# A change to a kernel

A Trainium2 kernel in raw Bass. Each change is traced through the code before it is run; then its result is given, and at the end why.

## The inputs

From the reference program:

~~~python
kernel_name = 'mk_macaron_d2_jaxref_r8_4ea749'
~~~

The reference program's inputs, by name, type and shape:

~~~text
L0_attn_x: float32 [8, 256, 128]
L0_attn_time_decay: float32 [128]
L0_attn_time_first: float32 [128]
L0_attn_W_tm: float32 [128, 384]
L0_attn_g1: float32 [128]
L0_attn_b1: float32 [128]
L0_attn_tmk: float32 [1, 1, 128]
L0_attn_tmv: float32 [1, 1, 128]
L0_attn_tmr: float32 [1, 1, 128]
L0_attn_W_cm: float32 [128, 512]
L0_attn_W_cp: float32 [512, 128]
L0_attn_g2: float32 [128]
L0_attn_b2: float32 [128]
L0_attn_cmk: float32 [1, 1, 128]
L0_attn_cmr: float32 [1, 1, 128]
L0_ffn_w_router: float32 [128, 8]
L0_ffn_fc1_w: float32 [8, 128, 256]
L0_ffn_fc2_w: float32 [8, 128, 128]
L0_ffn_gate_w: float32 [128, 256]
L0_ffn_up_w: float32 [128, 256]
L0_ffn_down_w: float32 [256, 128]
L1_attn_W_in: float32 [256, 128]
L1_attn_W_dt: float32 [16, 128]
L1_attn_b_dt: float32 [16]
L1_attn_W_B: float32 [1024, 128]
L1_attn_W_C: float32 [1024, 128]
L1_attn_W_out: float32 [128, 128]
L1_attn_A_log: float32 [16]
L1_ffn_w12: float32 [8, 256, 128]
L1_ffn_w3: float32 [8, 128, 128]
L1_ffn_shared_w1: float32 [512, 128]
L1_ffn_shared_w2: float32 [512, 128]
L1_ffn_shared_w3: float32 [128, 512]
L1_ffn_router_w: float32 [8, 128]
L1_ffn_expert_bias: float32 [8]
~~~

## The kernel

This version passes the check below. Parts that the changes do not touch are left out, as marked.

~~~python
from contextlib import ExitStack
import concourse.bass as bass
from concourse import mybir
ALU = mybir.AluOpType
ACT = mybir.ActivationFunctionType
AX = mybir.AxisListType
F32 = mybir.dt.float32
F32R = mybir.dt.float32r
BF16 = mybir.dt.bfloat16
U32 = mybir.dt.uint32
P = 128
BATCH, SEQ = 8, 256
# ... lines 13 to 15 left out
BLK = BT * P
# ... lines 17 to 20 left out
class Count:
    def __init__(self, sem):
        self.sem = sem
        self.base = 0
    def at(self, value):
        least = value if isinstance(value, int) else value.min_val
        assert least + self.base > 0
        return value + self.base
# ... lines 29 to 72 left out
def ffn_stream(nc, tag, counts, spare, sb, ps, x, xt, consts, kinds, gate_dram, norm, loads=(), splits=(), out_dram=None, entry=None, begun=0, tail=None, heads=None, opening=None):
# ... lines 74 to 91 left out
    c = counts
# ... lines 93 to 118 left out
    with ExitStack() as ctx:
# ... lines 120 to 383 left out
        def _(dve):
# ... lines 385 to 451 left out
            def add_out(n):
                after(dve, c["ot"], n + 1)
                xb = x[:, bass.ts(n % NBLK, BT)]
                nc.vector.scalar_tensor_tensor(out=xb, in0=ps_o[:].rearrange("p (j c) -> p j c", j=BT), scalar=0.5,
                                               in1=xb, op0=ALU.mult, op1=ALU.add).then_inc(c["out"].sem, 1)
            def body(n):
                U = kind(n).units
                for p in range(U):
# ... lines 460 to 464 left out
                    if p == 0 and n:
                        add_out(n - 1)
# ... lines 467 to 553 left out
            if tail:
                tail.add_out(dve, -1, BATCH - 1, last_bank)
# ... lines 556 to 558 left out
            add_out(BLOCKS - 1)
        @block.gpsimd
        def _(pool):
# ... lines 562 to 615 left out
            if opening:
                G.memset(consts["ident"][:], 0.0).then_inc(c["filled"].sem, 1)
                G.memset(consts["minus_half"][:], -0.5).then_inc(c["filled"].sem, 1)
                G.iota(rank[:], [[0, BT], [1, EXPERTS]], base=0, channel_multiplier=0,
                       allow_small_or_imprecise_dtypes=True).then_inc(c["filled"].sem, 1)
                pool.wait_ge(c["filled"].sem, c["filled"].at(3))
                G.affine_select(out=consts["ident"][:], in_=consts["ident"][:], compare_op=ALU.not_equal, fill=1.0, base=0,
# ... lines 623 to 678 left out
    for n in range(BLOCKS):
        for name in per:
            c[name].base += 1
        for name in ("a", "b", "sil", "p1", "hhi", "hlo", "down"):
            c[name].base += kind(n).units
        for name in ("gap", "g12") if kind(n).softmax else ("score",):
            c[name].base += 1
        for k in range(ROWS):
            c[f"row{k}"].base += 32
        c["stored"].base += 16
        c["prod"].base += EXPERTS
    if heads:
        for name in ("xn", "xt", "xhi", "xlo", "stats", "moments", "veps", "rstd"):
            c[name].base += 3
    if out_dram is not None:
        c["io"].base += 16 * NBLK
    if opening:
        c["filled"].base += 4
    c["raw_hi"].base += len(splits)
    c["raw_lo"].base += len(splits)
# ... lines 699 to 751 left out
def rwkv_phase(nc, counts, spare, sb, ps, x, xt, consts, w, v, entry, norm):
# ... lines 753 to 756 left out
    c = counts
    with ExitStack() as ctx:
# ... lines 759 to 770 left out
        kx, sq = tiles("kx", [P, BLK]), tiles("sq", [P, BLK])
# ... lines 772 to 790 left out
        def _(pe):
# ... lines 792 to 814 left out
            def turn_x2(m):
                h = m % 2
                pe.wait_ge(c["r_x2"].sem, c["r_x2"].at(m + 1))
                pe.wait_ge(c["r_g"].sem, c["r_g"].at(m + 1))
                for j in range(BT):
                    b, s = j // 2, j % 2
                    last = pe.transpose(key_bank(m)[:, bass.ts(j, P)], x2[h][:, b, 1 + s * P:1 + (s + 1) * P], ident[:])
                last.then_inc(c["r_t2"].sem, 1)
            def turn_z2(m):
                h = m % 2
                pe.wait_ge(c["r_tok2"].sem, c["r_tok2"].at(m + 1))
                pe.wait_ge(c["r_y"].sem, c["r_y"].at(m + 1))
                for j in range(BT):
                    last = pe.transpose(val_bank(m)[:, bass.ts(j, P)], ytok[m][:, j], ident[:])
                last.then_inc(c["r_t3"].sem, 1)
            def grow(n):
                m, j = n // GROWN, n % GROWN
                pe.wait_ge(c["r_zf2"].sem, c["r_zf2"].at(m + 1))
                if n >= 2:
                    pe.wait_ge(c["r_kx"].sem, c["r_kx"].at(n - 1))
                pe.matmul(kk_bank(n)[:], w["cm"][:, j], zf2[m % 2][:], start=True, stop=True).then_inc(c["r_kk"].sem, 1)
            def shrink(n):
                m, j = n // GROWN, n % GROWN
                pe.wait_ge(c["r_sq"].sem, c["r_sq"].at(n + 1))
                if j == 0 and m:
                    pe.wait_ge(c["r_out"].sem, c["r_out"].at(m))
                pe.matmul(grown[2][:], w["cp"][:, j], sq[n % 2][:], start=j == 0, stop=j == GROWN - 1).then_inc(c["r_vv"].sem, 1)
# ... lines 842 to 851 left out
                pe.wait_ge(c["xn"].sem, c["xn"].at(m + 1))
                pe.wait_ge(c["r_tr"].sem, c["r_tr"].at(NBLK))
                for j in range(BT):
                    last = pe.transpose(mixed[4][:, bass.ts(j, P)], norm["xn"][:, j], ident[:])
                last.then_inc(c["xt"].sem, 1)
            def idle(signal, m, count):
                pe.wait_ge(c[signal].sem, c[signal].at(m + 1))
                for j in range(count):
                    pe.transpose(grown[2][:, bass.ts(j % BT, P)], ident[:], ident[:])
            turn_in(1)
            mix_rec(0)
            mix_key(1)
            mix_val(0)
            mix_rec(1)
            mix_val(1)
            idle("r_th", 0, 12)
            idle("r_aa", 0, 12)
            idle("r_q2", 0, 12)
            turn_x2(0)
            idle("r_st2", 0, 14)
            idle("r_aa", 1, 14)
            turn_z2(0)
            turn_x2(1)
            turn_in(2)
            grow(0)
            grow(1)
            mix_key(2)
            grow(2)
            shrink(0)
            shrink(1)
            turn_z2(1)
            grow(3)
            mix_rec(2)
            turn_in(3)
            grow(4)
            shrink(2)
            mix_key(3)
            shrink(3)
            grow(5)
            mix_val(2)
            mix_val(3)
# ... lines 893 to 913 stand in the diff
            grow(12)
            grow(13)
            turn_out(2)
            grow(14)
            grow(15)
            shrink(12)
            shrink(13)
            shrink(14)
            shrink(15)
            head_turn(0)
            turn_out(3)
        @block.scalar
        def _(act):
            A = nc.scalar.activation
            def tokens(m, which):
                act.wait_ge(c["r_rs"].sem, c["r_rs"].at(m + 1))
                if m >= 2:
                    act.wait_ge(c["r_tt"].sem, c["r_tt"].at(m - 1))
                last = apply_norm(nc, x, entry, m, which)
                if which:
                    last.then_inc(c["r_tok"].sem, 1)
            def take_y(m):
                h = m % 2
                act.wait_ge(c["r_tt"].sem, c["r_tt"].at(m + 1))
                if m >= 2:
                    act.wait_ge(c["r_x2"].sem, c["r_x2"].at(m - 1))
                take_turned(nc, y0[h], key_bank(m)).then_inc(c["r_y0"].sem, 1)
            def take_z(m):
                h = m % 2
                act.wait_ge(c["r_tt"].sem, c["r_tt"].at(m + 1))
                if m >= 2:
                    act.wait_ge(c["r_x2"].sem, c["r_x2"].at(m - 1))
                A(zf[h][:], val_bank(m)[:], ACT.Identity, bias=v["b1"], scale=v["g1"]).then_inc(c["r_zf"].sem, 1)
            def decays(m):
                h = m % 2
                act.wait_ge(c["r_low"].sem, c["r_low"].at(m + 1))
                A(t1[h][:], t1[h][:], ACT.Exp)
                A(t2[h][:], t2[h][:], ACT.Exp, scale=-1.0).then_inc(c["r_d"].sem, 1)
            def logs(m):
                h = m % 2
                act.wait_ge(c["r_S"].sem, c["r_S"].at(m + 1))
                A(sums[h][:, 1:1 + BLK], sums[h][:, 1:1 + BLK], ACT.Ln).then_inc(c["r_ln"].sem, 1)
            def factors(m):
                h = m % 2
                act.wait_ge(c["r_low2"].sem, c["r_low2"].at(m + 1))
                A(t1[h][:], t1[h][:], ACT.Exp)
                A(t2[h][:], t2[h][:], ACT.Exp, scale=-1.0).then_inc(c["r_e"].sem, 1)
            def thresh(m):
                h = m % 2
                act.wait_ge(c["r_g2"].sem, c["r_g2"].at(m + 1))
                if m >= 2:
                    act.wait_ge(c["r_q2"].sem, c["r_q2"].at(m - 1))
                A(th[h][:], gam[h][:], ACT.Tanh, bias=v["nuwh"], scale=0.5).then_inc(c["r_th"].sem, 1)
            def receive(m):
                h = m % 2
                act.wait_ge(c["r_r"].sem, c["r_r"].at(m + 1))
                if m >= 2:
                    act.wait_ge(c["r_p"].sem, c["r_p"].at(m - 1))
                A(gate_of(m), mixed[4][:], ACT.Tanh, scale=0.5).then_inc(c["r_tr"].sem, 1)
            def shifted_k(m):
                h = m % 2
                act.wait_ge(c["r_wrap"].sem, c["r_wrap"].at(m + 1))
                if m >= 2:
                    act.wait_ge(c["r_kx"].sem, c["r_kx"].at(GROWN * (m - 1)))
                A(seqs(xpk[h][:]), prev(x2[h]), ACT.Copy, scale=v["omck"]).then_inc(c["r_xk"].sem, 1)
            def shifted_r(m):
                h = m % 2
                act.wait_ge(c["r_wrap"].sem, c["r_wrap"].at(m + 1))
                if m >= 2:
                    act.wait_ge(c["r_gate"].sem, c["r_gate"].at(m - 1))
                A(seqs(xpr[h][:]), prev(x2[h]), ACT.Copy, scale=v["omcr"]).then_inc(c["r_xr"].sem, 1)
            def tokens2(m):
                h = m % 2
                act.wait_ge(c["r_rs2"].sem, c["r_rs2"].at(m + 1))
                if m >= 2:
                    act.wait_ge(c["r_t3"].sem, c["r_t3"].at(m - 1))
                for j in range(BT):
                    last = A(ytok[m][:, j], key_bank(m)[:, bass.ts(j, P)], ACT.Identity, bias=rs[h][:, 3, j:j + 1],
                             scale=rs[h][:, 1, j:j + 1])
                last.then_inc(c["r_tok2"].sem, 1)
            def take_z2(m):
                h = m % 2
                act.wait_ge(c["r_t3"].sem, c["r_t3"].at(m + 1))
                if m >= 2:
                    act.wait_ge(c["r_kk"].sem, c["r_kk"].at(GROWN * (m - 1)))
                    act.wait_ge(c["r_rr"].sem, c["r_rr"].at(m - 1))
                A(zf2[h][:], val_bank(m)[:], ACT.Identity, bias=v["b2"], scale=v["g2"]).then_inc(c["r_zf2"].sem, 1)
            def receive2(m):
# ... lines 1002 to 1007 stand in the diff
            act.wait_ge(c["r_vec"].sem, c["r_vec"].at(1))
            take_y(1)
            take_z(1)
            decays(0)
            receive(0)
            logs(0)
            decays(1)
            factors(0)
            thresh(0)
            logs(1)
            receive(1)
            tokens(2, 0)
            thresh(1)
            factors(1)
            tokens(2, 1)
            tokens(3, 0)
            tokens2(0)
            shifted_k(0)
            take_z2(0)
            take_z(2)
            take_y(2)
            shifted_r(0)
            shifted_r(1)
            shifted_k(1)
            tokens2(1)
            decays(2)
            tokens(3, 1)
            take_z2(1)
            receive(2)
            receive2(0)
            take_z(3)
            take_y(3)
            logs(2)
            receive2(1)
            thresh(2)
            factors(2)
            decays(3)
# ... lines 1045 to 1061 stand in the diff
            V = nc.vector
            def measure(m):
                take_stats(nc, x, entry, m).then_inc(c["r_st"].sem, 1)
                dve.wait_ge(c["r_st"].sem, c["r_st"].at(m + 1))
                take_moments(nc, entry, m).then_inc(c["r_mom"].sem, 1)
            def running_max(m):
                h = m % 2
                dve.wait_ge(c["r_k"].sem, c["r_k"].at(m + 1))
                for b in range(NS):
                    last = V.tensor_tensor_scan(mx[h][:, b, 1:T1], v["w"].broadcast_to([P, SEQ]),
                                                seqs(key_bank(m)[:])[:, b], LOW, ALU.add, ALU.max)
                last.then_inc(c["r_M"].sem, 1)
            def lead(m):
                h = m % 2
                dve.wait_ge(c["r_M"].sem, c["r_M"].at(m + 1))
                if m >= 2:
                    dve.wait_ge(c["r_th"].sem, c["r_th"].at(m - 1))
                V.scalar_tensor_tensor(out=seqs(gam[h][:]), in0=prev(mx[h]), scalar=v["w"], in1=seqs(key_bank(m)[:]),
                                       op0=ALU.add, op1=ALU.subtract).then_inc(c["r_g"].sem, 1)
            def parts(m):
                h = m % 2
                dve.wait_ge(c["r_g"].sem, c["r_g"].at(m + 1))
                V.tensor_scalar(t1[h][:], gam[h][:], 0.0, None, ALU.min)
                V.tensor_scalar(t2[h][:], gam[h][:], 0.0, None, ALU.max).then_inc(c["r_low"].sem, 1)
            def total(m):
                h = m % 2
                dve.wait_ge(c["r_d"].sem, c["r_d"].at(m + 1))
                V.tensor_tensor_scan(sums[h][:, 1:1 + BLK], t1[h][:], t2[h][:], 0.0, ALU.mult, ALU.add).then_inc(c["r_S"].sem, 1)
            def lead2(m):
                h = m % 2
                dve.wait_ge(c["r_ln"].sem, c["r_ln"].at(m + 1))
                V.tensor_tensor(gam[h][:], gam[h][:], sums[h][:, 0:BLK], ALU.add).then_inc(c["r_g2"].sem, 1)
            def parts2(m):
                h = m % 2
                dve.wait_ge(c["r_g2"].sem, c["r_g2"].at(m + 1))
                V.tensor_scalar(t1[h][:], gam[h][:], 0.0, None, ALU.min)
                V.tensor_scalar(t2[h][:], gam[h][:], 0.0, None, ALU.max).then_inc(c["r_low2"].sem, 1)
            def numerator(m):
                h = m % 2
                dve.wait_ge(c["r_e"].sem, c["r_e"].at(m + 1))
                dve.wait_ge(c["r_v"].sem, c["r_v"].at(m + 1))
                V.tensor_tensor(t2[h][:], t2[h][:], val_bank(m)[:], ALU.mult).then_inc(c["r_ev"].sem, 1)
            def numerators(m):
                h = m % 2
                dve.wait_ge(c["r_ev"].sem, c["r_ev"].at(m + 1))
                V.tensor_tensor_scan(aa[h][:, 1:1 + BLK], t1[h][:], t2[h][:], 0.0, ALU.mult, ALU.add).then_inc(c["r_aa"].sem, 1)
            def apart(m):
                h = m % 2
                dve.wait_ge(c["r_aa"].sem, c["r_aa"].at(m + 1))
                V.tensor_tensor(t1[h][:], aa[h][:, 0:BLK], val_bank(m)[:], ALU.subtract).then_inc(c["r_q"].sem, 1)
            def blend(m):
                h = m % 2
                dve.wait_ge(c["r_q"].sem, c["r_q"].at(m + 1))
                dve.wait_ge(c["r_th"].sem, c["r_th"].at(m + 1))
                V.scalar_tensor_tensor(out=t1[h][:], in0=th[h][:], scalar=1.0, in1=t1[h][:], op0=ALU.add,
                                       op1=ALU.mult).then_inc(c["r_q2"].sem, 1)
# ... lines 1118 to 1120 left out
                V.scalar_tensor_tensor(out=t2[h][:], in0=t1[h][:], scalar=0.5, in1=val_bank(m)[:], op0=ALU.mult,
                                       op1=ALU.add).then_inc(c["r_y"].sem, 1)
            def received(m):
                h = m % 2
                dve.wait_ge(c["r_y"].sem, c["r_y"].at(m + 1))
                dve.wait_ge(c["r_tr"].sem, c["r_tr"].at(m + 1))
                V.scalar_tensor_tensor(out=t1[h][:], in0=gate_of(m), scalar=1.0, in1=t2[h][:], op0=ALU.add,
                                       op1=ALU.mult).then_inc(c["r_p"].sem, 1)
            def residual(m):
                h = m % 2
                dve.wait_ge(c["r_p"].sem, c["r_p"].at(m + 1))
                if m >= 2:
                    dve.wait_ge(c["r_ot"].sem, c["r_ot"].at(m - 1))
                V.scalar_tensor_tensor(out=mid(x2[h]), in0=seqs(t1[h][:]), scalar=0.5, in1=mid(y0[h]), op0=ALU.mult,
                                       op1=ALU.add).then_inc(c["r_x2"].sem, 1)
            def wrap(m):
                h = m % 2
                dve.wait_ge(c["r_x2"].sem, c["r_x2"].at(m + 1))
                V.tensor_copy(x2[h][:, :, 0:1], x2[h][:, :, SEQ:T1]).then_inc(c["r_wrap"].sem, 1)
            def measure2(m):
                h = m % 2
                dve.wait_ge(c["r_t2"].sem, c["r_t2"].at(m + 1))
                for j in range(BT):
                    last = V.bn_stats(stats[h][:, j], key_bank(m)[:, bass.ts(j, P)])
                last.then_inc(c["r_st2"].sem, 1)
                dve.wait_ge(c["r_st2"].sem, c["r_st2"].at(m + 1))
                for j in range(BT):
                    last = V.bn_aggr(mom[h][:, j], stats[h][:, j])
                last.then_inc(c["r_mom2"].sem, 1)
            def gate_in(m):
                h = m % 2
                dve.wait_ge(c["r_zf2"].sem, c["r_zf2"].at(m + 1))
                dve.wait_ge(c["r_xr"].sem, c["r_xr"].at(m + 1))
                V.scalar_tensor_tensor(out=xpr[h][:], in0=zf2[h][:], scalar=v["cmr"], in1=xpr[h][:], op0=ALU.mult,
                                       op1=ALU.add).then_inc(c["r_rr"].sem, 1)
            def shift(n):
                dve.wait_ge(c["r_kk"].sem, c["r_kk"].at(n + 1))
                dve.wait_ge(c["r_xk"].sem, c["r_xk"].at(n // GROWN + 1))
                if n >= 2:
                    dve.wait_ge(c["r_sq"].sem, c["r_sq"].at(n - 1))
                V.scalar_tensor_tensor(out=kx[n % 2][:], in0=kk_bank(n)[:], scalar=v["cmk"], in1=xpk[n // GROWN % 2][:],
# ... lines 1162 to 1167 stand in the diff
                                       op1=ALU.mult).then_inc(c["r_sq"].sem, 1)
            def gated(m):
                h = m % 2
                dve.wait_ge(c["r_vv"].sem, c["r_vv"].at(GROWN * (m + 1)))
                dve.wait_ge(c["r_tr2"].sem, c["r_tr2"].at(m + 1))
                if m >= 2:
                    dve.wait_ge(c["r_ot"].sem, c["r_ot"].at(m - 1))
                V.scalar_tensor_tensor(out=tg[h][:], in0=xpr[h][:], scalar=1.0, in1=grown[2][:], op0=ALU.add,
                                       op1=ALU.mult).then_inc(c["r_gate"].sem, 1)
            def add_out(m):
                dve.wait_ge(c["r_ot"].sem, c["r_ot"].at(m + 1))
                xb = x[:, bass.ts(m, BT)]
                V.tensor_tensor(xb, grown[2][:].rearrange("p (j c) -> p j c", j=BT), xb, ALU.add).then_inc(c["r_out"].sem, 1)
            def head_measure(m):
                if m:
                    dve.wait_ge(c["xn"].sem, c["xn"].at(m))
                dve.wait_ge(c["r_out"].sem, c["r_out"].at(m + 1))
                for j in range(BT):
                    last = V.bn_stats(norm["stats"][:, j], x[:, m * BT + j])
                last.then_inc(c["stats"].sem, 1)
                dve.wait_ge(c["stats"].sem, c["stats"].at(m + 1))
                for j in range(BT):
                    last = V.bn_aggr(norm["moments"][:, j], norm["stats"][:, j])
                last.then_inc(c["moments"].sem, 1)
            def head_normal(m):
                dve.wait_ge(c["rstd"].sem, c["rstd"].at(m + 1))
                for j in range(BT):
                    last = V.scalar_tensor_tensor(out=norm["xn"][:, j], in0=x[:, m * BT + j], scalar=norm["moments"][:, j, 0:1],
                                                  in1=norm["rstd"][:, j:j + 1].broadcast_to([P, P]), op0=ALU.subtract,
                                                  op1=ALU.mult)
                last.then_inc(c["xn"].sem, 1)
            def head_low(m):
                dve.wait_ge(c["xhi"].sem, c["xhi"].at(m + 1))
                some = bass.ts(m, BLK)
                V.tensor_tensor(xt[1][:, some], mixed[4][:], xt[0][:, some].bitcast(F32), ALU.subtract).then_inc(c["xlo"].sem, 1)
            dve.wait_ge(c["r_vec"].sem, c["r_vec"].at(1))
            for h in range(2):
                V.memset(mx[h][:, :, 0:1], LOW)
                V.memset(sums[h][:, 0:1], 0.0)
                V.memset(aa[h][:, 0:1], 0.0)
            running_max(0)
# ... lines 1209 to 1215 left out
            lead2(0)
            parts2(0)
            total(1)
            numerator(0)
            numerators(0)
            apart(0)
            blend(0)
            output(0)
            received(0)
            lead2(1)
            residual(0)
            parts2(1)
            measure2(0)
            numerator(1)
            numerators(1)
            apart(1)
            blend(1)
            wrap(0)
            output(1)
            received(1)
            residual(1)
            wrap(1)
            measure2(1)
            shift(0)
            shift(1)
            square(0)
            square(1)
            running_max(2)
            lead(2)
            parts(2)
            shift(2)
            gate_in(0)
            total(2)
            gate_in(1)
            shift(3)
            square(2)
            square(3)
            shift(4)
            square(4)
            lead2(2)
            running_max(3)
            parts2(2)
            lead(3)
            parts(3)
            numerator(2)
            numerators(2)
            total(3)
            gated(0)
# ... lines 1264 to 1297 stand in the diff
            shift(11)
            square(11)
            head_measure(0)
# ... lines 1301 to 1313 stand in the diff
            head_measure(1)
            head_low(0)
            add_out(3)
        @block.gpsimd
        def _(pool):
            G = nc.gpsimd
            half = consts["minus_half"]
            def scale(m):
                scale_norms(nc, pool, c, consts, entry, m)
            def scale2(m):
                r, mean, var = rs[m % 2], mom[m % 2][:, :, 0], mom[m % 2][:, :, 1]
                pool.wait_ge(c["r_mom2"].sem, c["r_mom2"].at(m + 1))
                G.tensor_scalar(r[:, 0], var, LN_EPS, None, ALU.add)
                G.tensor_scalar(r[:, 2], mean, -1.0, None, ALU.mult).then_inc(c["r_c3"].sem, 1)
                pool.wait_ge(c["r_c3"].sem, c["r_c3"].at(2 * m + 1))
                G.tensor_tensor(r[:, 1], r[:, 0], half[:, 0:BT], ALU.pow).then_inc(c["r_c3"].sem, 1)
                pool.wait_ge(c["r_c3"].sem, c["r_c3"].at(2 * m + 2))
                G.tensor_tensor(r[:, 3], r[:, 1], r[:, 2], ALU.mult).then_inc(c["r_rs2"].sem, 1)
            def head_scale(m):
                pool.wait_ge(c["moments"].sem, c["moments"].at(m + 1))
                G.tensor_scalar(norm["veps"][:], norm["moments"][:, :, 1], LN_EPS, None, ALU.add).then_inc(c["veps"].sem, 1)
                pool.wait_ge(c["veps"].sem, c["veps"].at(m + 1))
                G.tensor_tensor(norm["rstd"][:], norm["veps"][:], half[:, 0:BT], ALU.pow).then_inc(c["rstd"].sem, 1)
            scale(3)
            scale2(0)
            scale2(1)
            scale2(2)
            scale2(3)
# ... lines 1342 to 1347 stand in the diff
            c[name].base += once[name]
        else:
            c[name].base += per.get(name, 1) * NBLK
# ... lines 1351 to 1356 stand in the diff
              "m_out m_sl").split()
SPENT = (RWKV_SEMS + [None] * len(MAMBA_SEMS))[:len(MAMBA_SEMS)]
class MambaHead:
    def __init__(self, sb, nc, counts, w_dt, vec, u, xt, ident):
        self.nc, self.c, self.w_dt, self.vec, self.u, self.xt, self.ident = nc, counts, w_dt, vec, u, xt, ident
        self.exp_a = sb("mb_expa", [P, HEADS], F32)
        self.na = sb("mb_na", [P, TILES, HEADS], F32)
        self.grid = sb("mb_grid", [P, TILES, HEADS], F32)
        self.cut = sb("mb_cut", [P, 2, TILES * HEADS], F32)
        self.cut_p = [sb("mb_cut" + p, [P, 2, TILES * HEADS], F32R) for p in ("hi", "lo")]
        self.gt_f, self.le_f, self.later = (sb("mb_" + n, [P, P], F32) for n in ("gt_f", "le_f", "later"))
        self.gt, self.le = (sb("mb_" + n, [P, P], F32R) for n in ("gt", "le"))
        self.odd, self.even, self.minus_odd, self.minus_low = (sb("mb_" + n, [P, 1], F32)
                                                               for n in ("odd", "even", "minus_odd", "minus_low"))
        self.own = sb("mb_own", [P, 4], F32)
    def steps(self, pe, a, b, bank):
        for t in range(a, b):
            last = three_pass(pe, bank[:, t], [q[:, bass.ts(t, P)] for q in self.xt], self.w_dt, True, True)
        last.then_inc(self.c["m_pu"].sem, 1)
    def biased(self, a, b, steps):
        return self.nc.vector.tensor_tensor(self.u[:, a:b], steps, self.vec["b_dt"][:].unsqueeze(1).broadcast_to(
            [P, b - a, HEADS]), ALU.add)
    def minus_size(self, a, b):
        some = self.u[:, a:b]
        return self.nc.vector.scalar_tensor_tensor(out=self.na[:, a:b], in0=some, scalar=-1.0, in1=some, op0=ALU.mult,
                                                   op1=ALU.min)
    def softplus(self, act, part, a, b):
        c, A, some = self.c, self.nc.scalar.activation, self.na[:, a:b]
        act.wait_ge(c["m_na"].sem, c["m_na"].at(part + 1))
        if part == 0:
            A(self.exp_a[:], self.vec["a_log"][:], ACT.Exp)
        A(some, some, ACT.Exp).then_inc(c["m_ex"].sem, 1)
        act.wait_ge(c["m_ex"].sem, c["m_ex"].at(part + 1))
        A(some, some, ACT.Ln, bias=1.0).then_inc(c["m_ln"].sem, 1)
    def step_sizes(self, dve, part, a, b):
        c, V, u, na = self.c, self.nc.vector, self.u[:, a:b], self.na[:, a:b]
        dve.wait_ge(c["m_ln"].sem, c["m_ln"].at(part + 1))
        V.scalar_tensor_tensor(out=u, in0=u, scalar=0.0, in1=na, op0=ALU.max, op1=ALU.add).then_inc(c["m_dt"].sem, 1)
        dve.wait_ge(c["m_dt"].sem, c["m_dt"].at(part + 1))
        V.scalar_tensor_tensor(out=na, in0=u, scalar=-1.0, in1=self.exp_a[:].unsqueeze(1).broadcast_to([P, b - a, HEADS]),
                               op0=ALU.mult, op1=ALU.mult).then_inc(c["m_dA"].sem, 1)
# ... lines 1398 to 1402 left out
        cut, cut_hi, cut_lo = (t[:, :, a * HEADS:b * HEADS] for t in (self.cut, *self.cut_p))
# ... lines 1404 to 1414 left out
    def triangles(self, pool):
# ... lines 1416 to 1419 left out
        G.affine_select(out=self.gt_f[:], in_=self.gt_f[:], compare_op=ALU.is_gt, fill=0.0, base=0,
                        pattern=[[-1, P]], channel_multiplier=1)
        G.affine_select(out=self.le_f[:], in_=self.le_f[:], compare_op=ALU.is_ge, fill=0.0, base=0,
# ... lines 1423 to 1438 left out
class MambaTail:
    def __init__(self, sb, nc, counts, x, zs, w_out, ident):
        self.nc, self.c, self.x, self.zs, self.w_out, self.ident = nc, counts, x, zs, w_out, ident
# ... lines 1442 to 1488 left out
    def add_out(self, dve, m, seq, bank):
        c = self.c
        dve.wait_ge(c["m_ow"].sem, c["m_ow"].at(m + 1))
        xb = self.x[:, bass.ts(seq, 2)]
        self.nc.vector.tensor_tensor(xb, bank[:, 2:4], xb, ALU.add).then_inc(c["m_out"].sem, 1)
def mamba_phase(nc, counts, spare, sb, ps, x, xt, consts, w, keep, spent, norm, head, tail):
    c = counts
    credit = {"m_out": 1, "m_cap": 2, "m_yc": 1, "m_sl": 1}
    for name, k in credit.items():
        c[name].base += k
    GROUPS = HEADS // 4
    PIECES = (0, 2, 1, 3)
    with ExitStack() as ctx:
# ... lines 1502 to 1518 left out
        cut, cut_p = head.cut, head.cut_p
# ... lines 1520 to 1702 left out
        def _(act):
            A = nc.scalar.activation
# ... lines 1705 to 1710 left out
            def bend(m):
                act.wait_ge(c["m_sl"].sem, c["m_sl"].at(m))
                A(bent, zs[:, bass.ds(m * 2, 2)], ACT.Tanh).then_inc(c["m_th"].sem, 1)
# ... lines 1714 to 1716 left out
            def section(h, m, first=False, more=True, head=None, group=None):
                for q in range(GROUPS):
                    for t in range(2):
                        g = m * 8 + (2 * q + t)
                        act.wait_ge(c["m_cap"].sem, c["m_cap"].at(g + 1))
                        A(sm[q % 2][t][:], sm[q % 2][t][:], ACT.Exp).then_inc(c["m_E"].sem, 1)
# ... lines 1723 to 1746 left out
            def take_in(k):
# ... lines 1748 to 1750 left out
                A(zs[:, tiles2], ps_in[k % 2][:, :, P:2 * P], ACT.Copy, scale=0.5).then_inc(c["m_zs"].sem, 1)
# ... lines 1752 to 1758 left out
            def take_ends(part, a, b):
                act.wait_ge(c["m_sum"].sem, c["m_sum"].at(part + 1))
                A(ee[:, :, a:b], ps_sum[part][:, :, a:b], ACT.Exp).then_inc(c["m_ee"].sem, 1)
# ... lines 1762 to 1790 left out
        def _(dve):
# ... lines 1792 to 1861 left out
            def section(h, m, first=False, more=True, measured=None, head=None, group=None):
# ... lines 1863 to 1892 left out
                if not first:
                    tail.add_out(dve, m - 1, m - 1, ps_y)
# ... lines 1895 to 2002 left out
            pool.wait_ge(c["filled"].sem, c["filled"].at(4))
            section(0, 0, first=True)
            pool.wait_ge(c["m_grid"].sem, c["m_grid"].at(8))
            pool.wait_ge(c["m_ee"].sem, c["m_ee"].at(3))
            section(1, 1)
            section(0, 2)
            pool.wait_ge(c["m_grid"].sem, c["m_grid"].at(10))
            with pool.Fori(0, 2) as i:
                section(1, i * 2 + 3, measured=i)
                section(0, i * 2 + 4)
            section(1, BATCH - 1, more=False)
        @block.sync
        def _(sp):
            for name, k in credit.items():
                sp.sem_inc(c[name].sem, k)
    for name, k in {"m_mask": 1, "m_grid": 10, "m_cut": 2, "m_rest": 2, "m_wide": 2, "m_pu": 1, "m_first": 1, "m_C": 4, "m_H": 4, "m_T": 4,
                    "m_st": 1, "m_mom": 1, "m_c": 1, "m_rs": 1, "m_tok": 1, "m_t": 1, "m_xh": 1, "m_xl": 1, "m_pj": 8, "m_zs": 8,
                    "m_u": 7, "m_na": 2, "m_ex": 2, "m_ln": 2, "m_dt": 2, "m_dA": 2, "m_dh": 2, "m_dl": 2, "m_sum": 2, "m_ee": 3,
                    "filled": 4}.items():
        c[name].base += k
    for name, k in {"m_bc": 4, "m_bh": 4, "m_mv": 1, "m_D": 8, "m_E": 8, "m_cap": 8, "m_CB": 8, "m_off": 4, "m_read": 8,
                    "m_xp": 1, "m_xd": 1, "m_Y": 4, "m_yc": 1, "m_sel": 1, "m_yo": 1, "m_yb": 1, "m_yt": 1, "m_yT": 1,
                    "m_yh": 1, "m_yl": 1, "m_ow": 1, "m_out": 1, "m_th": 1, "m_sl": 1}.items():
        c[name].base += k * BATCH
def program(nc, a, out):
    with ExitStack() as ctx:
        def sb(name, shape, dt):
            return ctx.enter_context(nc.sbuf_tensor(name, shape, dt))
        def sem(name):
            return ctx.enter_context(nc.semaphore(name))
        x = sb("x", [P, TILES, P], F32)
        xt = [sb(f"xt_{s}", [P, TOKENS], F32R) for s in ("hi", "lo")]
        consts = {
            "ident": sb("ident", [P, P], F32),
            "iota8": sb("iota8", [P, BT, EXPERTS], F32),
            "minus_half": sb("minus_half", [P, TILES], F32),
        }
        bias = sb("bias", [P, EXPERTS], F32)
        norm = {"stats": sb("norm_stats", [P, BT, 6], F32), "moments": sb("norm_moments", [P, BT, 2], F32),
                "veps": sb("norm_veps", [P, BT], F32), "rstd": sb("norm_rstd", [P, BT], F32),
                "xn": sb("norm_xn", [P, BT, P], F32)}
        names = ("a b sil p1 hhi hlo prod row0 row1 row2 row3 store stored down route xn xt xhi xlo lg lgs lgt gth gates gt gts acc_s ot out "
# ... lines 2045 to 2050 stand in the diff
        gate_dram = nc.dram_tensor("gate_rows", (NBLK * EXPERTS * BT, P), F32, kind="Internal").ap()
        x_dram = a["L0_attn_x"].rearrange("b (h p) c -> p (b h) c", p=P)
        out_dram = out.rearrange("b (h p) c -> p (b h) c", p=P)
        def ffn_jobs(w, gate, up, down, e_up, e_down, router):
            S = w.shared
            jobs = [((S, 2, P), [(lambda r: r[:, :, 0], gate), (lambda r: r[:, :, 1], up)]) + tuple(t[:, 0:S] for t in w.up),
                    ((S, P), [(lambda r: r, down)]) + tuple(t[:, 0:S] for t in w.down)]
            for h in range(2):
                s = slice(S + 4 * h, S + 4 * h + 4)
                jobs.append(((4, 2, P), [(lambda r: r.rearrange("p e a c -> p e (a c)"), e_up[:, 4 * h:4 * h + 4])])
                            + tuple(t[:, s] for t in w.up))
            jobs.append(((EXPERTS, P), [(lambda r: r, e_down)]) + tuple(t[:, S:S + EXPERTS] for t in w.down))
            jobs.insert(2, ((EXPERTS,), [(lambda r: r, router)]) + tuple(t[:] for t in w.router))
            return jobs
        def ps(name, shape, dt):
            return nc.psum_tensor(name, shape, dt)
        def scoped(name, shape, dt):
            return nc.sbuf_tensor(name, shape, dt)
        def owned(scope):
            return lambda name, shape, dt: scope.enter_context(nc.sbuf_tensor(name, shape, dt))
        def whole(r):
            return r
        w1_jobs = ffn_jobs(
            w1, a["L1_ffn_shared_w1"].rearrange("d (s i) -> d s i", i=P), a["L1_ffn_shared_w2"].rearrange("d (s i) -> d s i", i=P),
            a["L1_ffn_shared_w3"].rearrange("(s i) c -> i s c", i=P), a["L1_ffn_w12"].rearrange("e d r -> d e r"),
            a["L1_ffn_w3"].rearrange("e r d -> r e d"), a["L1_ffn_router_w"])
        kept = {"xraw": sb("mb_xraw", [P, TILES, P], F32)}
        mb_vec = {"b_dt": sb("mb_bdt", [P, HEADS], F32), "a_log": sb("mb_alog", [P, HEADS], F32)}
        stage_a = kept["xraw"][:].rearrange("p t c -> p (t c)")
        stage_b = sb("mb_stage", [P, 3 * P + HEADS], F32)
        mb_raws = [stage_b[:, 0:2 * P], stage_b[:, 3 * P:3 * P + HEADS], stage_b[:, 2 * P:3 * P],
                   stage_a[:, 0:8 * P], stage_a[:, 8 * P:16 * P]]
        row = [P, HEADS]
        mb_sources = [a["L1_attn_W_in"], a["L1_attn_W_dt"], a["L1_attn_W_out"], a["L1_attn_W_B"], a["L1_attn_W_C"]]
        mb = RawWeights(None, counts, "mb", [(None, [(whole, source)], None, None) for source in mb_sources], [
            (mb_vec["b_dt"][:], a["L1_attn_b_dt"].rearrange("(q e) -> q e", q=1).broadcast_to(row)),
            (mb_vec["a_log"][:], a["L1_attn_A_log"].rearrange("(q e) -> q e", q=1).broadcast_to(row))], raws=mb_raws)
        layer0 = ctx.enter_context(ExitStack())
        w0 = FfnWeights(owned(layer0), "w0", 2)
        w0_jobs = ffn_jobs(
            w0, a["L0_ffn_gate_w"].rearrange("d (s i) -> d s i", i=P), a["L0_ffn_up_w"].rearrange("d (s i) -> d s i", i=P),
# ... lines 2092 to 2122 left out
        rw_set = RawWeights(None, counts, "rw", [
# ... lines 2124 to 2128 left out
        w1_set = RawWeights(owned(raw_scope), counts, "w1", w1_jobs, one_semaphore=False)
# ... lines 2130 to 2132 left out
        w0_set = RawWeights(None, counts, "w0", [w0_jobs[k] for k in (0, 2, 3, 1, 4, 5)], one_semaphore=False, raws=places)
        w1_set.arrived = [(count, total + used) for (count, total), (_, used) in zip(w1_set.arrived, w0_set.arrived)]
        def mamba_head():
            kept["u"] = stage_b[:, 0:TILES * HEADS].rearrange("p (t h) -> p t h", h=HEADS)
            return MambaHead(owned(ctx), nc, counts, mb_w["dt"], mb_vec, kept["u"], xt, consts["ident"])
        def mamba_stage(head):
            keep = owned(ctx)
            kept.update(zs=keep("mb_zs", [P, TILES, P], F32))
            tail = MambaTail(keep, nc, counts, x, kept["zs"], mb_w["out"], consts["ident"])
            mamba_phase(nc, counts, spare, scoped, ps, x, xt, consts, mb_w, kept, w0.down, norm, head, tail)
# ... lines 2143 to 2148 left out
        for k, stage in enumerate(STAGES):
# ... lines 2150 to 2153 left out
            if stage[:3] == "ffn" and (k == 0 or STAGES[k - 1][:3] != "ffn"):
# ... lines 2155 to 2159 left out
                ffn_stream(nc, f"p{k}", counts, spare, scoped, ps, x, xt, consts, [ffn_kind(n) for n in stages], gate_dram, norm,
# ... lines 2161 to 2165 left out
            if stage == "rwkv":
                rwkv_phase(nc, counts, spare, scoped, ps, x, xt, consts, rw, v, entry, norm)
                rwkv_scope.close()
        if STAGES[-1][:3] != "ffn":
            with nc.Block() as block:
                @block.sync
                def _(sp):
                    sp.dma_start(out_dram, x[:]).then_inc(counts["io"].sem, 16)
                    sp.wait_ge(counts["io"].sem, counts["io"].at(16))
# ... lines 2175 to 2200 left out
~~~

## The check

Each version is built for the chip and then run in the instruction-level simulator with its race detector on. The run must end, and the outputs must be finite and agree with the reference within bounds. A version can fail by a data race, a semaphore race, a deadlock, NaN or inf, wrong values, a read of memory that it has not written, or a refusal by the build. The simulator fills memory that was never written with NaN and refuses most reads of bytes that still belong to an earlier tile.

## Change 1, to the kernel above

~~~diff
--- before.py
+++ after.py
@@ -893,21 +893,21 @@
             mix_rec(3)
             turn_out(0)
             grow(6)
+            turn_x2(2)
+            shrink(4)
             grow(7)
-            shrink(4)
-            turn_x2(2)
             shrink(5)
             shrink(6)
+            turn_z2(2)
             shrink(7)
-            turn_z2(2)
+            grow(8)
+            grow(9)
             turn_out(1)
-            grow(8)
             turn_x2(3)
-            grow(9)
+            shrink(8)
+            shrink(9)
             grow(10)
-            shrink(8)
             grow(11)
-            shrink(9)
             turn_z2(3)
             shrink(10)
             shrink(11)
@@ -1002,6 +1002,13 @@
                 h = m % 2
                 act.wait_ge(c["r_rr"].sem, c["r_rr"].at(m + 1))
                 A(xpr[h][:], xpr[h][:], ACT.Tanh, scale=0.5).then_inc(c["r_tr2"].sem, 1)
+            def square(n):
+                act.wait_ge(c["r_kx"].sem, c["r_kx"].at(n + 1))
+                act.wait_ge(c["r_sq"].sem, c["r_sq"].at(n))
+                act.wait_ge(c["r_vv"].sem, c["r_vv"].at(n - 1))
+                A(kx[n % 2][:], kx[n % 2][:], ACT.Relu).then_inc(c["r_rect"].sem, 1)
+                act.wait_ge(c["r_rect"].sem, c["r_rect"].at(RECT.index(n) + 1))
+                A(sq[n % 2][:], kx[n % 2][:], ACT.Square).then_inc(c["r_sq"].sem, 1)
             def head_high(m):
                 act.wait_ge(c["xt"].sem, c["xt"].at(m + 1))
                 nc.scalar.copy(xt[0][:, bass.ts(m, BLK)], mixed[4][:]).then_inc(c["xhi"].sem, 1)
@@ -1045,17 +1052,21 @@
             logs(3)
             receive(3)
             thresh(3)
+            factors(3)
             shifted_k(2)
             shifted_r(2)
-            factors(3)
             tokens2(2)
             take_z2(2)
+            square(8)
+            square(9)
             tokens2(3)
             shifted_k(3)
             take_z2(3)
             shifted_r(3)
             receive2(2)
             receive2(3)
+            square(12)
+            square(14)
             head_high(0)
         @block.vector
         def _(dve):
@@ -1162,6 +1173,8 @@
                                        op0=ALU.mult, op1=ALU.add).then_inc(c["r_kx"].sem, 1)
             def square(n):
                 dve.wait_ge(c["r_kx"].sem, c["r_kx"].at(n + 1))
+                if n - 1 in RECT:
+                    dve.wait_ge(c["r_sq"].sem, c["r_sq"].at(n))
                 if n >= 2:
                     dve.wait_ge(c["r_vv"].sem, c["r_vv"].at(n - 1))
                 V.scalar_tensor_tensor(out=sq[n % 2][:], in0=kx[n % 2][:], scalar=0.0, in1=kx[n % 2][:], op0=ALU.max,
@@ -1264,34 +1277,32 @@
             apart(2)
             blend(2)
             output(2)
+            received(2)
+            residual(2)
+            add_out(0)
+            lead2(3)
+            parts2(3)
+            measure2(2)
+            wrap(2)
             shift(5)
             square(5)
             shift(6)
-            received(2)
-            add_out(0)
-            residual(2)
-            lead2(3)
-            wrap(2)
-            parts2(3)
-            measure2(2)
+            numerator(3)
+            numerators(3)
             square(6)
             shift(7)
+            apart(3)
             square(7)
-            numerator(3)
-            numerators(3)
+            blend(3)
+            shift(8)
             gated(1)
-            apart(3)
-            blend(3)
             output(3)
             received(3)
             residual(3)
-            shift(8)
-            square(8)
-            measure2(3)
             add_out(1)
             shift(9)
+            measure2(3)
             shift(10)
-            square(9)
             gate_in(2)
             square(10)
             wrap(3)
@@ -1301,13 +1312,11 @@
             gate_in(3)
             gated(2)
             shift(12)
-            square(12)
             shift(13)
             square(13)
             add_out(2)
             shift(14)
             shift(15)
-            square(14)
             square(15)
             head_normal(0)
             gated(3)
@@ -1342,6 +1351,7 @@
             head_scale(0)
             head_scale(1)
     per = {"r_kk": 4, "r_kx": 4, "r_sq": 4, "r_vv": 4, "r_c1": 2, "r_c3": 2}
+    c["r_rect"].base += len(RECT)
     once = {"r_prep": 1, "r_om": 1, "r_uw": 1, "r_vec": 1}
     for name in RWKV_SEMS:
         if name in once:
@@ -1351,6 +1361,7 @@
 RWKV_SEMS = ("r_st r_mom r_rs r_tok r_tt r_y0 r_zf r_k r_v r_r r_M r_g r_low r_d r_S r_ln r_g2 r_low2 r_e r_th r_tr r_ev r_aa "
              "r_q r_q2 r_y r_p r_x2 r_wrap r_t2 r_st2 r_mom2 r_rs2 r_tok2 r_t3 r_zf2 r_xk r_xr r_rr r_tr2 r_kk r_kx r_sq r_vv r_gate "
              "r_ot r_out r_prep r_om r_uw r_vec r_c1 r_c3").split()
+RECT = (8, 9, 12, 14)
 HEADS, STATE, HEAD_DIM = 16, 64, 8
 MAMBA_SEMS = ("m_pu m_first m_th m_st m_mom m_c m_rs m_tok m_t m_xh m_xl m_pj m_u m_na m_ex m_ln m_dt m_dA m_dh m_dl m_zs m_sum m_ee "
               "m_bc m_bh m_mask m_grid m_cut m_rest m_wide m_C m_H m_T m_mv m_D m_cap m_E m_CB m_off m_read m_xp m_xd m_Y m_yc m_sel m_yo m_yb m_yt m_yT m_yh m_yl m_ow "
@@ -2045,6 +2056,7 @@
                  "stats moments veps rstd score gap key top hot share g12 filled io raw0 raw1 raw2 raw3 raw4 raw5 raw_hi raw_lo x0 x1 x2 rw_raw w1_raw mb_raw").split()
         counts = {n: Count(sem("s_" + n)) for n in names}
         counts.update({n: Count(sem(n)) for n in RWKV_SEMS})
+        counts["r_rect"] = Count(sem("r_rect"))
         counts.update({n: counts[spent] if spent else Count(sem(n)) for n, spent in zip(MAMBA_SEMS, SPENT)})
         spare = {n: sem("spare_" + n) for n in ("pe", "act", "dve", "pool")}
         w1 = FfnWeights(sb, "w1", 4)
~~~

### Trace

1. Hunks in order.
 - PE: reorders `turn_x2(2)`, `turn_z2(2)`, `grow(7..11)` and `shrink(4..9)`. It touches `kk_bank`, `grown[2]`, `key_bank`, `val_bank`.
 - ACT: new `square(n)` (Relu in place on `kx`, Square into `sq`; `r_kx`, `r_sq`, `r_vv`, `r_rect`).
 - ACT order: `factors(3)` earlier; squares 8, 9, 12, 14 added.
 - DVE `square`: extra `r_sq` wait if `n - 1 in RECT`.
 - DVE order: `received(2)`, `residual(2)`, `add_out(0)`, `measure2(2)` and `wrap(2)` come earlier, block 3 work is interleaved, four squares are removed.
 - `r_rect` base, `RECT`, and the new semaphore.

2. Squares run. DVE has 0..7, 10, 11, 13, 15; ACT has 8, 9, 12, 14. All sixteen occur once, so `r_sq` still grows by `per` 4 × NBLK = 16.

3. Can two engines increment `r_sq` out of order? ACT waits `r_sq` at n: 8, 9, 12, 14. DVE waits at 10, 13 and 15 because 9, 12 and 14 are in `RECT`; square 11 follows 10 on the strict FIFO DVE queue. Every increment follows the previous one, so `shrink(8)` waiting for 9 can only mean square 8. Closed by the two `r_sq` waits.

4. `r_rect`: indices 0..3 give waits 1..4, all incremented by ACT alone; base grows by 4. It is outside `RWKV_SEMS`, so the `SPENT` pairing is unchanged. Relu to Square is a same-engine read after write, and the `r_rect` wait orders it.

5. Buffers of ACT square 8. `kx[0]` is written by `shift(8)`; `r_kx` at 9 orders the read. `sq[0]` was read by `shrink(6)`; `r_vv` at 7 covers it. `shift(10)` overwrites `kx[0]` after `r_sq` at 9, when Relu and Square are done. For 14: `r_kx` 15, `r_sq` 14, `r_vv` 13. DVE square 11 overwrites ACT's `sq[1]` from 9; the wait of 10 in square 10 covers it, and `r_vv` 10 covers `shrink(9)`. Both functions take SBUF tiles, legal on ScalarE; relu and square need no special set by the Trainium skill's ScalarE activation page (cheap ones fill every set; square's membership is not spelled out, the back end places the load). Square of relu equals max(k,0)·k. The dtype of `tiles` is left out.

6. Does early `residual(2)` overwrite `x2[0]` while ACT reads it? It waits `r_ot` 1, after `gated(0)`, which waits `r_tr2` 1. `receive2(0)` follows `shifted_k(0)` and `shifted_r(0)` in ACT's FIFO. `residual(3)` has the same chain through `gated(1)` and `receive2(1)`. Closed.

7. `mom`/`rs` reuse: `measure2(2)` waits `r_t2` 3; PE issued `turn_z2(0)` earlier, waiting `r_tok2` 1, hence after `scale2(0)` and `tokens2(0)`. `measure2(3)` likewise follows `turn_z2(1)`. `key_bank` readers DVE then ACT are separated by `r_mom2` and `r_rs2`.

8. Deadlock walk, middle. `turn_out(0)` frees `residual(2)`; `grow(6)` needs `r_kx` 5, done. `turn_x2(2)` needs `r_x2` 3, then `measure2(2)` proceeds. `lead2(3)` needs `logs(3)`, whose `total(3)` came earlier; `parts2(3)` frees `factors(3)`, then `numerator(3)`. `shrink(4)` needs `r_out` 1, issued before; it frees `square(6)`. `grow(7)` needs `r_kx` 6 from `shift(5)`; `shrink(5)` frees `square(7)`.

9. `shift(8)` sits before `gated(1)` and needs `grow(8)`. That needs `r_zf2` 3: `turn_z2(2)` after `tokens2(2)`, whose predecessors `shifted_k(2)` and `shifted_r(2)` need `wrap(2)` and `r_gate` 1, both earlier. `shrink(7)` needs square 7, before `shift(8)`. No cycle.

10. `gated(1)` has `r_vv` 8; `turn_out(1)` follows `grow(9)` (`r_kx` 8, met). Then `residual(3)`, `add_out(1)`, `turn_x2(3)`. `shrink(8)` needs ACT square 8 and `r_out` 2. `shift(9)` frees square 9, `shrink(9)`, `grow(10)`, `shift(10)`. `measure2(3)` needs only `turn_x2(3)`, ahead of them.

11. Last trips: ACT `receive2(3)` needs `gate_in(3)`, which needs `take_z2(3)` and `shifted_r(3)`, both earlier in ACT; they need `wrap(3)` and `turn_z2(3)`. Then square 12 needs `shift(12)`; DVE waits for it at square 13. `shift(14)` needs `r_sq` 13, `shift(15)` 14. Square 14 needs `shrink(12)` (`r_out` 3 from `add_out(2)`). `square(15)` needs `r_vv` 14: `shrink(13)`. `head_high(0)` follows with nothing behind it blocked.

12. PSUM: `grown[2]` passes `gated`, `turn_out`, `add_out`, `shrink` under `r_vv`, `r_gate`, `r_ot`, `r_out`; `grow` before `turn_out(1)` writes `kk_bank`, guarded by `r_kx`. The definition of `kk_bank` is left out. `turn_z2(3)` waits `r_y` 4, after DVE's `val_bank(3)` reads.

13. Weighing: no fault found. The riskiest access is ACT's write of `sq[n % 2]` with shared `r_sq` counting, closed by `r_sq` at n and `r_vv` at n - 1. The forecast is a pass, with small doubt from the omitted bank and dtype lines.

Verdict before the run: it passes the check (chance of passing: 88 in 100).

### Result

The version passed the check. It also gave the right result on a Trainium2 chip.

## Why change 1 passed

A near version deadlocked:

~~~text
DeadlockException: Deadlock detected!
simulate(): machine quiescent with 26 timeline(s) still parked — deadlock:
  core 0 I-2039: parked on SemWait { wait: SyncWait { sync_type: semaphore, id: 202, ant_name: Some("r_out"), wait_mode: sem_ge_imm, wait_value: Some(2), wait_reg: None }, receive_overhead_ns: 29 }
  core 0 I-2262: parked on SemWait { wait: SyncWait { sync_type: semaphore, id: 188, ant_name: Some("r_rs2"), wait_mode: sem_ge_imm, wait_value: Some(4), wait_reg: None }, receive_overhead_ns: 4 }
[cut]
~~~

From that version to this one:

~~~diff
--- before.py
+++ after.py
@@ -904,6 +904,6 @@
             grow(9)
             turn_out(1)
+            turn_x2(3)
             shrink(8)
-            turn_x2(3)
             shrink(9)
             grow(10)
@@ -1300,7 +1300,7 @@
             received(3)
             residual(3)
+            add_out(1)
             shift(9)
             measure2(3)
-            add_out(1)
             shift(10)
             gate_in(2)
~~~

The riskiest place is block 2's first use of `grown[2]`. `shrink(8)` has m = 2, j = 0, so it waits `r_out` at 2, which only `add_out(1)` supplies. PE and DVE issue in program order, so nothing queued before `add_out(1)` on DVE may depend on `shrink(8)` or on a call that PE queues behind it.

In the near version DVE ran `measure2(3)` before `add_out(1)`. Its first wait is `r_t2` at 4, from `turn_x2(3)`. PE had `shrink(8)` before `turn_x2(3)`. The cycle is `shrink(8)` → `add_out(1)` → `measure2(3)` → `turn_x2(3)` → `shrink(8)`.

The message fits: I-2039 on `r_out` 2 is `shrink(8)`; the other printed wait with that value, in `head_measure(1)`, stands behind `add_out(1)` in DVE's own queue, so it cannot be reached first. I-2262 on `r_rs2` 4 is likely ACT's `tokens2(3)`, starved because `scale2(3)` needs `measure2(3)`. The cut lines are unseen.

Here `turn_x2(3)` stands before `shrink(8)`, and `add_out(1)` directly follows `residual(3)`, before `measure2(3)`. By the code each move alone breaks that cycle; neither alone was run. `turn_x2(3)` needs `residual(3)`, which precedes both. The deciding rule comes from the code's waits plus the skill's in-order queues; the message confirms the cycle's PE end.

The trace in hindsight. The forecast was right. Step 10 decided it: it puts `residual(3)`, `add_out(1)` and `turn_x2(3)` ahead of `shrink(8)` with `r_out` 2, and finds that `turn_x2(3)` is what `measure2(3)` needs. It does not spell out the four-link cycle that the order avoids. Step 13 ranks the shared `r_sq` count as riskiest, though the near version failed in the `r_out` order. Steps 6, 8, 10 and 12 rest on the left-out body of `turn_out`, step 12 also on `kk_bank`, and step 5 left the `tiles` dtype open. The pass settles these for this check, and the chip gave the right result.

To carry over. When calls are reordered on several in-order engines, take each guarded accumulator restart such as `shrink(8)`, find the call that supplies its wait, and follow every wait queued before that supplier back to the waiting engine.
